# Splitting each substep's matmuls on TensorE into a high part and a delayed low part, with separate release semaphores for the two operand rings

A Trainium2 kernel in raw Bass, reviewed for correctness before it was run.

## The reference

~~~python
import numpy as np
import jax
import jax.numpy as jnp
def _softmax(x, axis=-1):
    return jax.nn.softmax(x, axis=axis)
def _gelu(x):
    return jax.nn.gelu(x, approximate=True)
def _silu(x):
    return jax.nn.silu(x)
def _sigmoid(x):
    return jax.nn.sigmoid(x)
def _layernorm(x, axis=-1, eps=1e-05):
    m = jnp.mean(x, axis=axis, keepdims=True)
    v = jnp.var(x, axis=axis, keepdims=True)
    return (x - m) / jnp.sqrt(v + eps)
def _scatter_add(tgt, idx, src, axis=0):
    return tgt.at[idx].add(src)
def _segment_sum(src, seg, n):
    return jax.ops.segment_sum(src, seg, n)
kernel_name = 'mk_adj_preln_d4_adj_r2_2ba728'
def setup_inputs(seed: int=0):
    np.random.seed(seed)
    _w = jnp.asarray
    def _rec_inputs():
        import jax
        import jax.numpy as jnp
        _gk = jax.random.key(seed)
        x = -0.0005207 + 1.001 * jax.random.normal(jax.random.fold_in(_gk, 1), (4096, 128), jnp.float32)
        _a = jax.random.bernoulli(jax.random.fold_in(_gk, 2), 0.00390625, (4096, 4096))
        _a = jnp.logical_or(_a, jnp.eye(4096, dtype=bool))
        _af = _a.astype(jnp.float32)
        _af = _af * jax.random.uniform(jax.random.fold_in(_gk, 3), (4096, 4096), jnp.float32, 0.05, 1)
        adj = _af
        return (x, adj)
    x, adj = _rec_inputs()
    def _L0_gnn_setup():
        import jax, jax.numpy as jnp
        import numpy as np
        N = 8192
        IN_DIM = 128
        OUT_DIM = 128
        def _message(X, A, W):
            deg = jnp.sum(A, axis=1, keepdims=True)
            A_norm = A / jnp.where(deg > 0, deg, 1.0)
            return A_norm @ X @ W
        key = jax.random.key(seed)
        k1, k2, k3, k4 = jax.random.split(key, 4)
        X = jax.random.normal(k1, (N, IN_DIM), dtype=jnp.float32)
        A = jax.random.uniform(k2, (N, N), dtype=jnp.float32)
        W_in = jax.random.normal(k3, (IN_DIM, OUT_DIM), dtype=jnp.float32) / np.sqrt(IN_DIM)
        W_out = jax.random.normal(k4, (IN_DIM, OUT_DIM), dtype=jnp.float32) / np.sqrt(IN_DIM)
        return {'X': X, 'A': A, 'W_in': W_in, 'W_out': W_out}
    _L0_gnn_all = _L0_gnn_setup()
    _L0_gnn_in = {k: v for k, v in _L0_gnn_all.items() if k in ('W_in', 'W_out')}
    del _L0_gnn_all
    def _L1_gnn_setup():
        import jax, jax.numpy as jnp
        import numpy as np
        N = 8192
        U = 128
        AVG_DEGREE = 32
        key = jax.random.key(seed)
        kx, ka, kw = jax.random.split(key, 3)
        x = jax.random.normal(kx, (N, U), dtype=jnp.float32)
        adj = (jax.random.uniform(ka, (N, N)) < AVG_DEGREE / N).astype(jnp.float32)
        W = jax.random.normal(kw, (U, U), dtype=jnp.float32) * 0.05
        b = jnp.zeros((U,), dtype=jnp.float32)
        return {'x': x, 'adj': adj, 'W': W, 'b': b}
    _L1_gnn_all = _L1_gnn_setup()
    _L1_gnn_in = {k: v for k, v in _L1_gnn_all.items() if k in ('W', 'b')}
    del _L1_gnn_all
    def _L2_gnn_setup():
        import jax, jax.numpy as jnp
        import numpy as np
        N = 4096
        F = 128
        U = 128
        EDGE_P = 0.002
        def adj_norm(adj):
            a_hat = adj + jnp.eye(adj.shape[0], dtype=adj.dtype)
            d_inv_sqrt = jax.lax.rsqrt(jnp.sum(a_hat, axis=-1))
            return a_hat * d_inv_sqrt[:, None] * d_inv_sqrt[None, :]
        key = jax.random.key(seed)
        k1, k2, k3 = jax.random.split(key, 3)
        a = (jax.random.uniform(k1, (N, N)) < EDGE_P).astype(jnp.float32)
        adj = jnp.maximum(a, a.T)
        x = jax.random.normal(k2, (N, F), dtype=jnp.float32)
        W = jax.random.normal(k3, (F, U), dtype=jnp.float32) * 0.05
        b = jnp.zeros((U,), dtype=jnp.float32)
        return {'x': x, 'adj': adj, 'W': W, 'b': b}
    _L2_gnn_all = _L2_gnn_setup()
    _L2_gnn_in = {k: v for k, v in _L2_gnn_all.items() if k in ('W', 'b')}
    del _L2_gnn_all
    def _L3_gnn_setup():
        import jax, jax.numpy as jnp
        import numpy as np
        N = 8192
        C = 128
        F = 128
        key = jax.random.key(seed)
        k1, k2, k3, k4 = jax.random.split(key, 4)
        X = jax.random.normal(k1, (N, C), dtype=jnp.float32)
        adj = jax.random.uniform(k2, (N, N), dtype=jnp.float32)
        W = jax.random.normal(k3, (C, F), dtype=jnp.float32) * 0.05
        b = jax.random.normal(k4, (F,), dtype=jnp.float32) * 0.05
        return {'X': X, 'adj': adj, 'W': W, 'b': b}
    _L3_gnn_all = _L3_gnn_setup()
    _L3_gnn_in = {k: v for k, v in _L3_gnn_all.items() if k in ('W', 'b')}
    del _L3_gnn_all
    return {'x': x, 'adj': adj, 'L0_gnn_W_in': _L0_gnn_in['W_in'], 'L0_gnn_W_out': _L0_gnn_in['W_out'], 'L1_gnn_W': _L1_gnn_in['W'], 'L1_gnn_b': _L1_gnn_in['b'], 'L2_gnn_W': _L2_gnn_in['W'], 'L2_gnn_b': _L2_gnn_in['b'], 'L3_gnn_W': _L3_gnn_in['W'], 'L3_gnn_b': _L3_gnn_in['b']}
def reference(x, adj, L0_gnn_W_in, L0_gnn_W_out, L1_gnn_W, L1_gnn_b, L2_gnn_W, L2_gnn_b, L3_gnn_W, L3_gnn_b):
    import jax
    import jax.numpy as jnp
    def _L0_gnn_ref(X, A, W_in, W_out):
        import jax, jax.numpy as jnp
        import numpy as np
        N = 8192
        IN_DIM = 128
        OUT_DIM = 128
        def _message(X, A, W):
            deg = jnp.sum(A, axis=1, keepdims=True)
            A_norm = A / jnp.where(deg > 0, deg, 1.0)
            return A_norm @ X @ W
        X_in = _message(X, A, W_in)
        X_out = _message(X, A.T, W_out)
        return X_in + X_out
    def _L1_gnn_ref(x, adj, W, b):
        import jax, jax.numpy as jnp
        import numpy as np
        N = 8192
        U = 128
        AVG_DEGREE = 32
        adj = jax.lax.stop_gradient(adj)
        neigh1 = adj @ x
        x1 = jax.nn.swish(neigh1 @ W + b)
        neigh2 = adj @ x1
        x2 = jax.nn.swish(neigh2 @ W + b)
        return x2
    def _L2_gnn_ref(x, adj, W, b):
        import jax, jax.numpy as jnp
        import numpy as np
        N = 4096
        F = 128
        U = 128
        EDGE_P = 0.002
        def adj_norm(adj):
            a_hat = adj + jnp.eye(adj.shape[0], dtype=adj.dtype)
            d_inv_sqrt = jax.lax.rsqrt(jnp.sum(a_hat, axis=-1))
            return a_hat * d_inv_sqrt[:, None] * d_inv_sqrt[None, :]
        adj_n = adj_norm(adj)
        h = adj_n @ x
        h = h @ W + b
        return jax.nn.relu(h)
    def _L3_gnn_ref(X, adj, W, b):
        import jax, jax.numpy as jnp
        import numpy as np
        N = 8192
        C = 128
        F = 128
        adj_hat = adj + jnp.eye(adj.shape[0], dtype=adj.dtype)
        d_inv_sqrt = 1.0 / jnp.sqrt(jnp.sum(adj_hat, axis=1))
        adj_norm = adj_hat * d_inv_sqrt[:, None] * d_inv_sqrt[None, :]
        out = adj_norm @ (X @ W) + b
        return jax.nn.relu(out)
    h = jnp.maximum(_layernorm(x, axis=-1), 0.0)
    x = x + _L0_gnn_ref(h, adj, L0_gnn_W_in, L0_gnn_W_out)
    h = jnp.maximum(_layernorm(x, axis=-1), 0.0)
    x = x + _L1_gnn_ref(h, adj, L1_gnn_W, L1_gnn_b)
    h = jnp.maximum(_layernorm(x, axis=-1), 0.0)
    x = x + _L2_gnn_ref(h, adj, L2_gnn_W, L2_gnn_b)
    h = jnp.maximum(_layernorm(x, axis=-1), 0.0)
    x = x + _L3_gnn_ref(h, adj, L3_gnn_W, L3_gnn_b)
    return x
_drawn_inputs = setup_inputs
def setup_inputs(seed=0):
    import zlib
    import numpy as np
    out = dict(_drawn_inputs(seed))
    spreads = {'L1_gnn_b': (0.0, 0.1), 'L2_gnn_b': (0.0, 0.531)}
    factors = {'L3_gnn_b': 7.403}
    for name, (base, spread) in spreads.items():
        noise = np.random.default_rng([zlib.crc32(name.encode()), seed]).standard_normal(out[name].shape)
        drawn = base * np.exp(spread * noise) if base else spread * noise
        out[name] = jnp.asarray(drawn.astype(out[name].dtype))
    for name, factor in factors.items():
        out[name] = (out[name] * factor).astype(out[name].dtype)
    return out
~~~

## The kernel before

This version passed the check below.

Parts that the change does not touch are left out, as marked.

~~~python
from contextlib import ExitStack
import concourse.bass as bass
from concourse import mybir
F32 = mybir.dt.float32
F32R = mybir.dt.float32r
ALU = mybir.AluOpType
ACT = mybir.ActivationFunctionType
AX_X = mybir.AxisListType.X
P = 128
EPS = 1e-5
def build_gnn_stack(nc, x, adj, adj_t, w_in, w_out, w1, b1, w2, b2, w3, b3, out):
    NB, D = x.shape[1], x.shape[2]
    assert D == P and NB == 32
    GB = 4
    GW = GB * P
    CB = 2 * GB
    CW = CB * P
    NG = NB // CB
    NQ = NB // GB
    NS = NB
    SWEEPS = 4
    TAIL = 4
    RING = 6
    RING0 = 8
    RAWS = 10
    RAWS1 = 14
    S0 = 2 * NG * NB
    ctx = ExitStack()
    with ctx:
        def sb(name, shape, dt=F32):
            return ctx.enter_context(nc.sbuf_tensor(name, shape, dt))
        def sem(name):
            return ctx.enter_context(nc.semaphore(name))
        x_sb = sb("x_sb", [P, NB, D])
        h_hi = [sb(f"h_hi{i}", [P, NB, D], F32R) for i in range(2)]
        h_lo = [sb(f"h_lo{i}", [P, NB, D], F32R) for i in range(2)]
        raw = sb("raw", [P, RAWS, CW])
        a_hi = sb("a_hi", [P, RING, CW], F32R)
        a_lo = sb("a_lo", [P, RING, CW], F32R)
        acc = sb("acc", [P, 2, NG - 1, CW])
        prod_t = sb("prod_t", [P, 2, GW])
        w_sb = sb("w_sb", [P, 5, D])
        b_sb = sb("b_sb", [P, 3, D])
        ident = sb("ident", [P, P])
        deg_part = sb("deg_part", [P, 2, NB, NG])
        deg = sb("deg", [P, 4, 2, CB])
        deg_sum = sb("deg_sum", [P, NB])
        inv = sb("inv", [P, 2, CB])
        d_isqrt = sb("d_isqrt", [P, NB])
        zt = sb("zt", [P, GW])
        act_raw = sb("act_raw", [P, GW])
        stats = sb("stats", [P, GB, 6])
        mv = sb("mv", [P, GB, 2])
# ... lines 54 to 59 left out
        minus_half = sb("minus_half", [P, 1])
        newton = sb("newton", [P, 3, GB])
        banks = [ctx.enter_context(nc.psum_tensor(f"bank{i}", [P, GW], F32)) for i in range(8)]
        run_ps = (banks[0:2], banks[2:4], banks[4:6])
        z_ps = banks[6:8]
        quarter_ps = (z_ps[1], banks[0])
        stats0 = zt[:, 0:6 * NB].rearrange("p (b s) -> p b s", s=6)
        mv0 = zt[:, 256:256 + 2 * NB].rearrange("p (b s) -> p b s", s=2)
        std0, rstd0, bias0 = (zt[:, 384 + i * NB:384 + (i + 1) * NB] for i in range(3))
        x_in = [sem(f"x_in{i}") for i in range(NG + 1)]
        const_in = sem("const_in")
        ident_made = sem("ident_made")
        eps_made = sem("eps_made")
        tile_in = [sem(f"tile_in{i}") for i in range(RAWS1)]
        stats0_ready = sem("stats0_ready")
        mv0_ready = sem("mv0_ready")
        std0_ready = sem("std0_ready")
        rstd0_ready = sem("rstd0_ready")
        bias0_ready = sem("bias0_ready")
        sub_hi = sem("sub_hi")
        sub_lo = sem("sub_lo")
        sub_used = sem("sub_used")
        part_copied = sem("part_copied")
        part_added = sem("part_added")
        prod_ready = sem("prod_ready")
        tail_ready = sem("tail_ready")
        z_ready = sem("z_ready")
        z_free = sem("z_free")
        zt_ready = sem("zt_ready")
        silu_ready = sem("silu_ready")
        scaled_ready = sem("scaled_ready")
        x_upd = sem("x_upd")
        stats_ready = sem("stats_ready")
        mv_ready = sem("mv_ready")
        std_ready = sem("std_ready")
        rstd_ready = sem("rstd_ready")
        newton_done = sem("newton_done")
        lnscale_ready = sem("lnscale_ready")
        lnbias_ready = sem("lnbias_ready")
        act_ready = sem("act_ready")
        h_hi_ready = sem("h_hi_ready")
        h_ready = sem("h_ready")
        deg_step = sem("deg_step")
# ... lines 103 to 105 left out
        runs = []
        seq = []
        step_end = []
        run_end = []
        for b in range(NG):
            for kind in range(2):
                for d in range(b + 1, NG):
                    runs.append((kind, d, b))
                    seq += [(len(runs) - 1, kind, d, b * CB + i, i == 0, i == CB - 1) for i in range(CB)]
                    run_end.append(len(seq) - 1)
            runs += [(0, b, b), (1, b, b)]
            for c in range(b, NG):
                for kind in range(2):
                    seq += [(len(runs) - 2 + kind, kind, b, c * CB + i, c == b and i == 0, c == NG - 1 and i == CB - 1)
                            for i in range(CB)]
            run_end += [len(seq) - 1 - CB, len(seq) - 1]
            step_end.append(len(seq) - 1)
        assert len(seq) == S0
        def run_of(kind, b):
            return runs.index((kind, b, b))
        def drained(r):
            first = sum(b == 0 for _, _, b in runs[:r + 1])
            return 2 * first, 2 * (r + 1 - first)
        order = {1: [(g, k0, k0 + CB) for g in range(3) for k0 in (0, CB)] + [(g, k0, k0 + CB) for k0 in (2 * CB, 3 * CB)
                                                                            for g in range(3)] + [(3, 0, NB)]}
        for sweep in (2, 3, 4):
            order[sweep] = [(0, 0, 3 * CB), (1, 0, 3 * CB), (0, 3 * CB, NB), (1, 3 * CB, NB), (2, 0, NB), (3, 0, NB)]
        pair_of = {(1, 0): 2, (1, 1): 0, (1, 2): 1, (1, 3): 2}
        for sweep in (2, 3, 4):
            for g in range(NG):
                pair_of[sweep, g] = (sweep - 2 + g) % 3
        passes = []
        for sweep in range(1, SWEEPS + 1):
            for g, k0, k1 in order[sweep]:
                passes += [(sweep, g, k) for k in range(k0, k1)]
        assert len(passes) == SWEEPS * NG * NS
        n_of = {what: S0 + i for i, what in enumerate(passes)}
        bank_before = {}
        for sweep in range(1, SWEEPS + 1):
            for g in range(NG):
                starts = [what for what in passes if what[2] == 0 and pair_of[what[:2]] == pair_of[sweep, g]
                          and n_of[what] < n_of[sweep, g, 0]]
                bank_before[sweep, g] = starts[-1][:2] if starts else None
        substeps = [(adj if kind else adj_t, d, k) for _, kind, d, k, _, _ in seq]
        substeps += [(adj_t, g, k) for _, g, k in passes]
        raw_place = [n % RAWS if n < S0 else (n - S0) % RAWS1 for n in range(len(substeps))]
        sub_place = [n % RING0 if n < S0 else (n - S0) % RING for n in range(len(substeps))]
        raw_before, sub_before, landed = [], [], []
        raw_last, sub_last, transfers = {}, {}, [0] * RAWS1
        for n in range(len(substeps)):
            raw_before.append(raw_last.get(raw_place[n]))
            raw_last[raw_place[n]] = n
            sub_before.append(sub_last.get(sub_place[n]))
            sub_last[sub_place[n]] = n
            transfers[raw_place[n]] += 16
            landed.append(transfers[raw_place[n]])
        def sub_raw(n):
            i = raw_place[n]
            return raw[:, i, :] if i < RAWS else acc[:, (i - RAWS) % 2, (i - RAWS) // 2, :]
        def partial(kind, d, half):
            return prod_t[:, half, :] if d == 0 else acc[:, kind, d - 1, half * GW:(half + 1) * GW]
        def split(ring, features, n):
            i = sub_place[n]
# ... lines 169 to 171 left out
            return features[:, k:k + CB, :].rearrange("p b f -> p (b f)")
        def sub_hi_of(n):
            return split(a_hi, h_hi[1], n)
        def sub_lo_of(n):
            return split(a_lo, h_lo[1], n)
        PLUS_AHEAD = 5
# ... lines 178 to 183 left out
        NORMED = 4
        FIRST = [(b, b + GB // 2) for b in range(0, CB, GB // 2)] + [(GB * q, GB * q + GB) for q in range(2, NQ)]
# ... lines 186 to 189 left out
        LN_BEFORE = {0: 0, 2: NQ, 3: 2 * NQ}
        SET_OF = {-1: 0, 0: 1, 1: 0, 2: 1, 3: 0}
        W_OF = {1: 2, 2: 2, 3: 3, 4: 4}
        B_OF = {1: 0, 2: 0, 3: 1, 4: 2}
# ... lines 194 to 210 left out
        PASS_WEIGHTS = places({1: 1, 2: 1, 3: 1, 4: 1})
        PASS_PROD = places({1: 3, 2: 3, 3: 3, 4: 3})
        PASS_Z = places({1: 5, 2: 5, 3: 6, 4: 5})
        PASS_SILU = places({1: 8, 2: 7})
        PASS_SCALE = places({3: 5})
        PASS_STATS = places({2: 8, 3: 8})
        PASS_AFFINE = places({2: 11, 3: 11})
        PASS_HI = places({1: 8, 2: 15, 3: 15})
        PASS_LO = places({1: 9, 2: 16, 3: 16})
        DRAIN = {run_end[r] + 7 - 3 * (runs[r][2] >= 2) + half: (r, half) for r in range(len(runs)) for half in range(2)}
        ROW_WEIGHTS, ROW_ADD = {}, {}
        COL_WEIGHTS, COL_ADD = {}, {}
        DEGREES = {step_end[b] + (9, 9, 6, 8)[b]: b for b in range(NG)}
# ... lines 224 to 229 left out
        STATS = {step_end[b] + at: 2 * b + half for b, half, at in
                 ((0, 0, 30), (0, 1, 50), (1, 0, 29), (1, 1, 38), (2, 0, 25), (2, 1, 35), (3, 0, 38), (3, 1, 50))}
        STD = {step_end[b] + at: 2 * b + half for b, half, at in
               ((0, 0, 35), (0, 1, 55), (1, 0, 33), (1, 1, 42), (2, 0, 29), (2, 1, 39), (3, 0, 42), (3, 1, 54))}
        AFFINE = {step_end[b] + at: 2 * b + half for b, half, at in
                  ((0, 0, 36), (0, 1, 56), (1, 0, 34), (1, 1, 43), (2, 0, 30), (2, 1, 40), (3, 0, 43), (3, 1, 55))}
        RELU = {step_end[b] + at: 2 * b + half for b, half, at in
                ((0, 0, 40), (0, 1, 60), (1, 0, 37), (1, 1, 46), (2, 0, 33), (2, 1, 43), (3, 0, 46), (3, 1, 58))}
        LO = {step_end[b] + at: 2 * b + half for b, half, at in
              ((0, 0, 41), (0, 1, 61), (1, 0, 38), (1, 1, 47), (2, 0, 34), (2, 1, 44), (3, 0, 47), (3, 1, 59))}
        DSQ = (S0 + 64, S0 + 67, S0 + 70)
        FIRST_STATS = {24: 4, 36: 5, 50: 6, 64: 7, 77: 8, 90: 9}
        FIRST_STD = {28: 4, 40: 5, 54: 6, 68: 7, 81: 8, 94: 9}
        FIRST_AFFINE = {29: 4, 41: 5, 55: 6, 69: 7, 82: 8, 95: 9}
        FIRST_RELU = {32: 4, 44: 5, 58: 6, 71: 7, 84: 8, 97: 9}
        FIRST_HI = {0: 1, 2: 2, 3: 3}
        FIRST_LO = {0: 1, 2: 2, 3: 3, 33: 4, 45: 5, 59: 6, 72: 7, 85: 8, 98: 9}
        def banks_of(sweep, g):
            return run_ps[pair_of[sweep, g]]
        LOAD_X = {16: 2, 36: 3, 62: 4}
        LOAD_W = {72 + 3 * i: i for i in range(5)}
        LOAD_B = {87 + 3 * i: i for i in range(3)}
        def act_blocks(b0, b1):
            return act_raw[:, :].rearrange("p (b f) -> p b f", b=GB)[:, b0 % GB:b0 % GB + b1 - b0, :]
        block = ctx.enter_context(nc.Block())
        @block.sync
        def _(sp):
# ... lines 257 to 259 left out
            def load(n):
                source, g, k = substeps[n]
                tile = source[g, k // 2, :, k % 2, :]
                if raw_before[n] is not None:
                    sp.wait_ge(sub_lo, raw_before[n] + 1)
                elif n >= S0:
                    sp.wait_ge(z_ready, (z_col(1, 1), z_col(1, 1), z_row(2, 1), z_col(2, 1))[raw_place[n] - RAWS] + 1)
                sp.dma_start(sub_raw(n), tile).then_inc(tile_in[raw_place[n]], 16)
            load_x(0)
            load_x(1)
            for n in range(RAWS):
                load(n)
            weights = (w_in, w_out, w1, w2, w3)
            biases = (b1, b2, b3)
            for n in range(RAWS, len(substeps)):
                load(n)
                if n in LOAD_X:
                    load_x(LOAD_X[n])
                if n in LOAD_W:
                    i = LOAD_W[n]
                    sp.dma_start(w_sb[:, i, :], weights[i]).then_inc(const_in, 16)
                if n in LOAD_B:
                    i = LOAD_B[n]
# ... lines 283 to 293 left out
        def _(pool):
# ... lines 295 to 300 left out
            def first_norm(i):
                b0, b1 = FIRST[i]
                for n in range(b0, b1):
                    last = pool.tensor_scalar(act_raw[:, n % GB * D:(n % GB + 1) * D], x_sb[:, n, :], mv0[:, n, 0:1],
                                             rstd0[:, n:n + 1], ALU.subtract, ALU.mult)
                last.then_inc(act_ready, 1)
            for i in range(1, NORMED):
                pool.wait_ge(rstd0_ready, chain_n(i) + 1)
                if i > 1:
                    pool.wait_ge(h_ready, i - 1)
                first_norm(i)
            for sweep in (2, 3):
                for q in range(NQ):
                    n = LN_BEFORE[sweep] + q
                    pool.wait_ge(mv_ready, n + 1)
                    pool.tensor_tensor(std[:, :], mv[:, :, 1], eps_sb[:, :].to_broadcast([P, GB]), ALU.add)\
                        .then_inc(std_ready, 1)
                    pool.wait_ge(std_ready, n + 1)
                    pool.tensor_tensor(rstd[:, :], std[:, :], minus_half[:, :].to_broadcast([P, GB]), ALU.pow)\
                        .then_inc(rstd_ready, 1)
        @block.scalar
        def _(act):
            act.wait_ge(eps_made, 1)
            act.activation(table_warm[:, :], eps_sb[:, :], ACT.Sqrt)
            def hi(n, accum=None):
                act.wait_ge(tile_in[raw_place[n]], landed[n])
                if n in plus_cols:
                    act.wait_ge(plus_ready, plus_n[n] + 1)
                if sub_before[n] is not None:
                    act.wait_ge(sub_used, sub_before[n] + 1)
                if accum is None:
                    act.activation(sub_hi_of(n), sub_raw(n), ACT.Copy).then_inc(sub_hi, 1)
                else:
                    act.activation(sub_hi_of(n), sub_raw(n), ACT.Copy, accum_out=accum).then_inc(sub_hi, 1)
            def first_std(i):
                blocks = slice(FIRST[i][0], FIRST[3 if i == 2 else i][1])
                act.wait_ge(mv0_ready, chain_n(i) + 1)
                act.activation(std0[:, blocks], mv0[:, blocks, 1], ACT.Sqrt, bias=eps_sb[:, 0:1]).then_inc(std0_ready, 1)
            def ln_std(q):
                n = LN_BEFORE[0] + q
                act.wait_ge(mv_ready, n + 1)
                act.activation(std[:, :], mv[:, :, 1], ACT.Sqrt, bias=eps_sb[:, 0:1]).then_inc(std_ready, 1)
            def split_hi(sweep, q):
                m = split_n(sweep, q)
                act.wait_ge(act_ready, m + 1)
                act.activation(h_hi[SET_OF[sweep]][:, GB * q:GB * q + GB, :],
                               act_raw[:, :].rearrange("p (b f) -> p b f", b=GB), ACT.Copy).then_inc(h_hi_ready, 1)
            def first_hi(i):
                b0, b1 = FIRST[i]
                act.wait_ge(act_ready, i + 1)
                act.activation(h_hi[0][:, b0:b1, :], act_blocks(b0, b1), ACT.Relu).then_inc(h_hi_ready, 1)
            def first_relu(i):
                b0, b1 = FIRST[i]
                act.wait_ge(bias0_ready, i - NORMED + 1)
                act.wait_ge(h_ready, i)
                for n in range(b0, b1):
                    last = act.activation(act_raw[:, n % GB * D:(n % GB + 1) * D], x_sb[:, n, :], ACT.Relu,
                                          bias=bias0[:, n:n + 1], scale=rstd0[:, n:n + 1])
                last.then_inc(act_ready, 1)
                act.wait_ge(act_ready, i + 1)
                act.activation(h_hi[0][:, b0:b1, :], act_blocks(b0, b1), ACT.Copy).then_inc(h_hi_ready, 1)
            def ln_relu(sweep, q):
                act.wait_ge(lnbias_ready, LN_BEFORE[sweep] + q + 1)
                act.wait_ge(h_ready, split_n(sweep, q))
                for b in range(GB):
                    last = act.activation(act_raw[:, b * D:(b + 1) * D], x_sb[:, GB * q + b, :], ACT.Relu,
                                          bias=lnbias[:, b:b + 1], scale=lnscale[:, b:b + 1])
                last.then_inc(act_ready, 1)
                split_hi(sweep, q)
            def copy_partial(r, half):
                kind, d, _ = runs[r]
                act.wait_ge(sub_used, run_end[r] + 1)
                if d == 0 and kind == 1:
                    act.wait_ge(z_ready, z_row(0, half) + 1)
                act.activation(partial(kind, d, half), run_ps[r % 3][half][:, :], ACT.Copy).then_inc(part_copied, 1)
            def prod_out(sweep, g, half):
                act.wait_ge(sub_used, n_of[sweep, g, NB - 1] + 1)
                act.wait_ge(z_ready, z_of(sweep, 2 * g + half) - 1)
                act.activation(prod_t[:, half, :], banks_of(sweep, g)[half][:, :], ACT.Copy).then_inc(prod_ready, 1)
            def scale_z(sweep, q):
                act.wait_ge(z_ready, z_of(sweep, q) + 1)
# ... lines 382 to 384 left out
                for b in range(GB):
                    last = act.activation(zt[:, b * D:(b + 1) * D], z_ps[q % 2][:, b * D:(b + 1) * D], ACT.Copy,
                                          scale=d_isqrt[:, GB * q + b:GB * q + b + 1])
                last.then_inc(scaled_ready, 1)
            def silu(sweep, q):
                act.wait_ge(zt_ready, z_of(sweep, q) - 16 + 1)
# ... lines 391 to 395 left out
            def first_layer(n):
# ... lines 397 to 400 left out
                if n in FIRST_RELU:
                    first_relu(FIRST_RELU[n])
                if n in DRAIN and runs[DRAIN[n][0]][2] == 0:
                    copy_partial(*DRAIN[n])
                if n in STD:
# ... lines 406 to 413 left out
            first_std(1)
            for n in range(S0):
                _, kind, d, k, _, _ = seq[n]
                hi(n, deg_part[:, 1 - kind, k, d:d + 1])
                if n == 0:
                    first_std(2)
                first_layer(n)
            for n in range(S0, len(substeps)):
                hi(n)
                first_layer(n)
# ... lines 424 to 435 left out
                        ln_relu(sweep, q)
            act.wait_ge(tail_ready, 1)
            act.wait_ge(z_ready, z_of(SWEEPS, NQ - 2) - 1)
            act.activation(prod_t[:, 0, :], banks_of(SWEEPS, NG - 1)[0][:, :], ACT.Copy).then_inc(prod_ready, 1)
            act.wait_ge(tail_ready, 2)
            act.wait_ge(z_ready, z_of(SWEEPS, NQ - 1) - 1)
            for quarter in range(2):
                cols = slice(quarter * GW // 2, (quarter + 1) * GW // 2)
                act.activation(prod_t[:, 1, cols], banks_of(SWEEPS, NG - 1)[1][:, cols], ACT.Copy).then_inc(prod_ready, 1)
        @block.vector
        def _(dve):
            def plus(n):
                block = sub_raw(n)[:, plus_cols[n]]
                if plus_n[n] == 0:
                    dve.wait_ge(ident_made, 2)
                dve.wait_ge(tile_in[raw_place[n]], landed[n])
                dve.tensor_tensor(block, block, ident[:, :], ALU.add).then_inc(plus_ready, 1)
            def lo(n):
                if n + PLUS_AHEAD in plus_cols:
                    plus(n + PLUS_AHEAD)
                dve.wait_ge(sub_hi, n + 1)
                dve.tensor_tensor(sub_lo_of(n), sub_raw(n), sub_hi_of(n).bitcast(F32), ALU.subtract).then_inc(sub_lo, 1)
            def first_bn(b0, b1):
                for b in range(b0, b1):
                    last = dve.bn_stats(stats0[:, b, :], x_sb[:, b, :])
                return last
            def first_aggr(i, b0, b1):
                dve.wait_ge(stats0_ready, chain_n(i) + 1)
                for b in range(b0, b1):
                    last = dve.bn_aggr(mv0[:, b, :], stats0[:, b, :])
                last.then_inc(mv0_ready, 1)
            def first_stats(i):
                b0, b1 = FIRST[i]
                dve.wait_ge(x_in[b0 // CB + 1], 16)
                first_bn(b0, b1).then_inc(stats0_ready, 1)
                first_aggr(i, b0, b1)
            def first_rstd(i, b0, b1):
                dve.wait_ge(std0_ready, chain_n(i) + 1)
                dve.reciprocal(rstd0[:, b0:b1], std0[:, b0:b1]).then_inc(rstd0_ready, 1)
            def first_affine(i):
                blocks = slice(*FIRST[i])
                first_rstd(i, *FIRST[i])
                dve.wait_ge(rstd0_ready, chain_n(i) + 1)
                dve.scalar_tensor_tensor(out=bias0[:, blocks], in0=mv0[:, blocks, 0], scalar=-1.0, in1=rstd0[:, blocks],
                                         op0=ALU.mult, op1=ALU.mult).then_inc(bias0_ready, 1)
            def first_norm(i):
                b0, b1 = FIRST[i]
                for n in range(b0, b1):
                    last = dve.tensor_scalar(act_raw[:, n % GB * D:(n % GB + 1) * D], x_sb[:, n, :], mv0[:, n, 0:1],
                                             rstd0[:, n:n + 1], ALU.subtract, ALU.mult)
                last.then_inc(act_ready, 1)
            def first_lo(i):
                b0, b1 = FIRST[i]
                dve.wait_ge(h_hi_ready, i + 1)
                if i < NORMED:
                    dve.scalar_tensor_tensor(out=h_lo[0][:, b0:b1, :], in0=act_blocks(b0, b1), scalar=0.0,
                                             in1=h_hi[0][:, b0:b1, :].bitcast(F32), op0=ALU.max, op1=ALU.subtract)\
                       .then_inc(h_ready, 1)
                else:
                    dve.tensor_tensor(h_lo[0][:, b0:b1, :], act_blocks(b0, b1), h_hi[0][:, b0:b1, :].bitcast(F32),
                                      ALU.subtract).then_inc(h_ready, 1)
            def split_lo(sweep, q):
                dst = SET_OF[sweep]
                dve.wait_ge(h_hi_ready, split_n(sweep, q) + 1)
                dve.tensor_tensor(h_lo[dst][:, GB * q:GB * q + GB, :],
                                  act_raw[:, :].rearrange("p (b f) -> p b f", b=GB),
                                  h_hi[dst][:, GB * q:GB * q + GB, :].bitcast(F32), ALU.subtract).then_inc(h_ready, 1)
            def ln_stats(sweep, q):
                n = LN_BEFORE[sweep] + q
                for b in range(GB):
                    last = dve.bn_stats(stats[:, b, :], x_sb[:, GB * q + b, :])
                last.then_inc(stats_ready, 1)
                dve.wait_ge(stats_ready, n + 1)
                for b in range(GB):
                    last = dve.bn_aggr(mv[:, b, :], stats[:, b, :])
                last.then_inc(mv_ready, 1)
            def ln_affine(sweep, q):
                n = LN_BEFORE[sweep] + q
# ... lines 514 to 538 left out
            def degrees(b):
                dve.wait_ge(sub_hi, step_end[b] + 1)
                link(dve.tensor_reduce(deg[:, 0, :, :], deg_part[:, :, CB * b:CB * b + CB, :], AX_X, ALU.add))
                link(dve.tensor_scalar(deg[:, 1, :, :], deg[:, 0, :, :], 0.0, None, ALU.max))
                link(dve.tensor_scalar(deg[:, 2, :, :], deg[:, 0, :, :], 0.0, None, ALU.is_le))
                link(dve.tensor_tensor(deg[:, 3, :, :], deg[:, 1, :, :], deg[:, 2, :, :], ALU.add))
                link(dve.reciprocal(inv[:, :, :], deg[:, 3, :, :]))
            def add_partial(r, half):
                kind, d, _ = runs[r]
                part = partial(kind, d, half)
                dve.wait_ge(sub_used, run_end[r] + 1)
                dve.wait_ge(part_copied, drained(len(runs) - 1)[0])
                if drained(r)[1] > 2:
                    dve.wait_ge(part_added, drained(r)[1] - 2 + half)
                dve.tensor_tensor(part, run_ps[r % 3][half][:, :], part, ALU.add).then_inc(part_added, 1)
            def add_scaled(zi, half, block0, which):
                dve.wait_ge(z_ready, zi + 1)
                if zi > 0:
                    dve.wait_ge(z_free, zi)
                for b in range(GB):
                    last = dve.scalar_tensor_tensor(out=x_sb[:, block0 + b, :], in0=z_ps[half][:, b * D:(b + 1) * D],
                                                    scalar=inv[:, which, half * GB + b:half * GB + b + 1],
                                                    in1=x_sb[:, block0 + b, :], op0=ALU.mult, op1=ALU.add)
                last.then_inc(z_free, 1)
            def z_out(sweep, q):
                zi = z_of(sweep, q)
# ... lines 565 to 594 left out
            def first_layer(n):
# ... lines 596 to 599 left out
                if n in FIRST_AFFINE:
                    first_affine(FIRST_AFFINE[n])
                if n in DRAIN and runs[DRAIN[n][0]][2] > 0:
                    add_partial(*DRAIN[n])
                if n in DEGREES:
# ... lines 605 to 618 left out
                if n == DSQ[0]:
                    link(dve.tensor_reduce(deg_sum[:, :], deg_part[:, 0, :, :], AX_X, ALU.add))
                    dve.tensor_scalar(d_isqrt[:, :], deg_sum[:, :], 1.0, None, ALU.add).then_inc(dsq_ready, 1)
                if n == DSQ[2]:
                    dve.wait_ge(dsq_ready, 2)
# ... lines 624 to 638 left out
            first_aggr(2, 4, 8)
            for n in range(S0):
                lo(n)
                if n == 0:
                    first_rstd(2, 4, 8)
                first_layer(n)
            for n in range(S0, len(substeps)):
                lo(n)
                first_layer(n)
# ... lines 648 to 656 left out
                    ln_affine(*PASS_AFFINE[n])
                if n in PASS_LO:
                    split_lo(*PASS_LO[n])
            z_out(SWEEPS, NQ - 2)
            for quarter in range(2):
                zi = z_of(SWEEPS, NQ - 1)
                blocks = slice(GB * NQ - GB + 2 * quarter, GB * NQ - GB + 2 * quarter + 2)
                cols = slice(quarter * GW // 2, (quarter + 1) * GW // 2)
                dve.wait_ge(z_ready, zi + 1 + quarter)
                if quarter == 0:
                    dve.wait_ge(x_upd, 3 * NQ - 1)
                for b in (2 * quarter, 2 * quarter + 1):
                    ins = dve.scalar_tensor_tensor(out=zt[:, b * D:(b + 1) * D], in0=quarter_ps[quarter][:, b * D:(b + 1) * D],
                                                   scalar=d_isqrt[:, GB * NQ - GB + b:GB * NQ - GB + b + 1],
                                                   in1=b_sb[:, B_OF[SWEEPS], :], op0=ALU.mult, op1=ALU.add)
                ins.then_inc(zt_ready, 1)
                dve.wait_ge(zt_ready, zi - 16 + 1 + quarter)
                dve.scalar_tensor_tensor(out=x_sb[:, blocks, :], in0=zt[:, cols].rearrange("p (b f) -> p b f", b=2),
                                         scalar=0.0, in1=x_sb[:, blocks, :], op0=ALU.max, op1=ALU.add).then_inc(x_upd, 1)
        @block.tensor
        def _(pe):
            def products(n, hi_w, lo_w, bank, start, stop):
                hi_a, lo_a = sub_hi_of(n), sub_lo_of(n)
                pe.wait_ge(sub_hi, n + 1)
                for weights in (hi_w, lo_w):
                    for half in range(2):
                        pe.matmul(bank[half][:, :], weights, hi_a[:, half * GW:(half + 1) * GW],
                                  start=start and weights is hi_w, stop=False)
                pe.wait_ge(sub_lo, n + 1)
                for half in range(2):
                    last = pe.matmul(bank[half][:, :], hi_w, lo_a[:, half * GW:(half + 1) * GW], start=False, stop=stop)
                last.then_inc(sub_used, 1)
            def tail_products(n, hi_w, lo_w, bank, half, stop):
                cols = slice(half * GW, (half + 1) * GW)
                pe.wait_ge(sub_hi, n + 1)
                for weights in (hi_w, lo_w):
                    pe.matmul(bank[half][:, :], weights, sub_hi_of(n)[:, cols], start=False, stop=False)
                pe.wait_ge(sub_lo, n + 1)
                last = pe.matmul(bank[half][:, :], hi_w, sub_lo_of(n)[:, cols], start=False, stop=stop)
                if stop:
                    last.then_inc(tail_ready, 1)
            def weight_product(zi, half, src, w):
                if zi >= 2:
                    pe.wait_ge(z_free if zi < 18 else zt_ready, zi - 1 if zi < 18 else zi - 2 - 16 + 1)
                for b in range(GB):
                    last = pe.matmul(z_ps[half][:, b * D:(b + 1) * D], src[:, b * P:(b + 1) * P], w_sb[:, w, :],
                                     start=True, stop=True)
                last.then_inc(z_ready, 1)
            def first_layer(n):
                if n in ROW_WEIGHTS:
                    b, half = ROW_WEIGHTS[n]
                    if b == 0:
                        if half == 0:
                            pe.wait_ge(const_in, 16 * 8)
                        pe.wait_ge(part_copied, drained(run_of(0, b))[0] - 1 + half)
                    else:
                        pe.wait_ge(part_added, drained(run_of(0, b))[1] - 1 + half)
                    weight_product(z_row(b, half), half, partial(0, b, half), 0)
                if n in COL_WEIGHTS:
                    b, half = COL_WEIGHTS[n]
                    if b == 0:
                        pe.wait_ge(part_copied, drained(run_of(1, b))[0] - 1 + half)
                    else:
                        pe.wait_ge(part_added, drained(run_of(1, b))[1] - 1 + half)
                    weight_product(z_col(b, half), half, partial(1, b, half), 1)
            def finish(sweep, g, half):
                pe.wait_ge(prod_ready, prod_of(sweep, 2 * g + half) + 1)
                weight_product(z_of(sweep, 2 * g + half), half, prod_t[:, half, :], W_OF[sweep])
            def finish_quarter(quarter):
                zi = z_of(SWEEPS, NQ - 1)
                pe.wait_ge(prod_ready, prod_of(SWEEPS, NQ - 1) + 1 + quarter)
                if quarter == 0:
                    pe.wait_ge(zt_ready, zi - 2 - 16 + 1)
                for b in (2 * quarter, 2 * quarter + 1):
                    last = pe.matmul(quarter_ps[quarter][:, b * D:(b + 1) * D], prod_t[:, 1, b * P:(b + 1) * P],
                                     w_sb[:, W_OF[SWEEPS], :], start=True, stop=True)
                last.then_inc(z_ready, 1)
            for n in range(S0):
                r, _, _, k, first, last = seq[n]
                if first and r >= 3:
                    copied, added = drained(r - 3)
                    pe.wait_ge(part_copied, copied)
                    if added:
                        pe.wait_ge(part_added, added)
                if n <= step_end[0]:
                    for i, (b0, _) in enumerate(FIRST):
                        if k == b0:
                            pe.wait_ge(h_ready, i + 1)
                products(n, h_hi[0][:, k, :], h_lo[0][:, k, :], run_ps[r % 3], first, last)
                first_layer(n)
            for n in range(S0, len(substeps) - TAIL):
                sweep, g, k = passes[n - S0]
                src = SET_OF[sweep - 1]
                if k == 0:
                    if bank_before[sweep, g] is None:
                        pe.wait_ge(part_added, drained(len(runs) - 3 + g)[1])
                    else:
                        bs, bg = bank_before[sweep, g]
                        pe.wait_ge(prod_ready, prod_of(bs, 2 * bg + 1) + 1)
                if g == 0 and k % GB == 0:
                    pe.wait_ge(h_ready, split_n(sweep - 1, k // GB) + 1)
                products(n, h_hi[src][:, k, :], h_lo[src][:, k, :], banks_of(sweep, g), k == 0, k == NB - 1)
                first_layer(n)
                if n in PASS_WEIGHTS:
                    sweep, q = PASS_WEIGHTS[n]
                    finish(sweep, q // 2, q % 2)
            bank = banks_of(SWEEPS, NG - 1)
            hi_set, lo_set = h_hi[SET_OF[SWEEPS - 1]], h_lo[SET_OF[SWEEPS - 1]]
            for half in range(2):
                for s in range(NS - TAIL, NS):
                    tail_products(n_of[SWEEPS, NG - 1, s], hi_set[:, s, :], lo_set[:, s, :], bank, half, s == NS - 1)
                    if half == 1 and s == NS - TAIL // 2 - 1:
                        finish(SWEEPS, NG - 1, 0)
            for quarter in range(2):
                finish_quarter(quarter)
_INS = ['x', 'adj', 'L0_gnn_W_in', 'L0_gnn_W_out', 'L1_gnn_W', 'L1_gnn_b', 'L2_gnn_W', 'L2_gnn_b',
        'L3_gnn_W', 'L3_gnn_b']
_BLOCKS = 32
def _tiled(a):
    n = a.shape[0]
    return a.reshape(n // 256, 2, 128, n // 1024, 1024).transpose(3, 0, 2, 1, 4)
def kernel(**inputs):
    import numpy as _np
    import concourse.bacc as _bacc
    from concourse import mybir as _mybir
    from concourse.bass_utils import run_bass_kernel_spmd as _run
    laid = {}
    for name in _INS:
# ... lines 785 to 790 left out
        else:
            laid[name] = a
    nc = _bacc.Bacc("TRN2", target_bir_lowering=False, num_devices=1)
    arrays, args = {}, []
    for name in laid:
        a = _np.ascontiguousarray(laid[name])
        arrays[f"in_{name}_dram"] = a
        args.append(nc.dram_tensor(f"in_{name}_dram", a.shape, _mybir.dt.from_np(a.dtype), kind="ExternalInput").ap())
    args.append(nc.dram_tensor("out_0_dram", (128, _BLOCKS, 128), _mybir.dt.float32, kind="ExternalOutput").ap())
    build_gnn_stack(nc, *args)
    r = _run(nc, [arrays], core_ids=[0])
    got = _np.asarray(r.results[0]["out_0_dram"]).reshape(128, _BLOCKS, 128)
    return _np.ascontiguousarray(got.transpose(1, 0, 2).reshape(_BLOCKS * 128, 128))
~~~

## The change

Each adjacency tile is split into a high part made by ScalarE and a low remainder made by VectorE. The change issues the four high matmuls of substep n before the two low matmuls of substep n-1, so TensorE need not stand waiting for the subtraction that has just begun. A new semaphore `hi_used` releases the high ring as soon as the high matmuls finish. VectorE takes over the `sub_used` wait before it writes the low ring again. The first eight substeps keep the old order, and a last `lo_products` call closes the pipeline before the tail.

~~~diff
--- before.py
+++ after.py
@@ -24,8 +24,9 @@
     RING0 = 8
     RAWS = 10
     RAWS1 = 14
     S0 = 2 * NG * NB
+    LO_BEHIND = 8
     ctx = ExitStack()
     with ctx:
         def sb(name, shape, dt=F32):
             return ctx.enter_context(nc.sbuf_tensor(name, shape, dt))
@@ -77,8 +78,9 @@
         rstd0_ready = sem("rstd0_ready")
         bias0_ready = sem("bias0_ready")
         sub_hi = sem("sub_hi")
         sub_lo = sem("sub_lo")
+        hi_used = sem("hi_used")
         sub_used = sem("sub_used")
         part_copied = sem("part_copied")
         part_added = sem("part_added")
         prod_ready = sem("prod_ready")
@@ -326,9 +328,9 @@
                 act.wait_ge(tile_in[raw_place[n]], landed[n])
                 if n in plus_cols:
                     act.wait_ge(plus_ready, plus_n[n] + 1)
                 if sub_before[n] is not None:
-                    act.wait_ge(sub_used, sub_before[n] + 1)
+                    act.wait_ge(hi_used, sub_before[n] + 1)
                 if accum is None:
                     act.activation(sub_hi_of(n), sub_raw(n), ACT.Copy).then_inc(sub_hi, 1)
                 else:
                     act.activation(sub_hi_of(n), sub_raw(n), ACT.Copy, accum_out=accum).then_inc(sub_hi, 1)
@@ -453,8 +455,10 @@
             def lo(n):
                 if n + PLUS_AHEAD in plus_cols:
                     plus(n + PLUS_AHEAD)
                 dve.wait_ge(sub_hi, n + 1)
+                if sub_before[n] is not None:
+                    dve.wait_ge(sub_used, sub_before[n] + 1)
                 dve.tensor_tensor(sub_lo_of(n), sub_raw(n), sub_hi_of(n).bitcast(F32), ALU.subtract).then_inc(sub_lo, 1)
             def first_bn(b0, b1):
                 for b in range(b0, b1):
                     last = dve.bn_stats(stats0[:, b, :], x_sb[:, b, :])
@@ -674,19 +678,36 @@
                 dve.scalar_tensor_tensor(out=x_sb[:, blocks, :], in0=zt[:, cols].rearrange("p (b f) -> p b f", b=2),
                                          scalar=0.0, in1=x_sb[:, blocks, :], op0=ALU.max, op1=ALU.add).then_inc(x_upd, 1)
         @block.tensor
         def _(pe):
-            def products(n, hi_w, lo_w, bank, start, stop):
-                hi_a, lo_a = sub_hi_of(n), sub_lo_of(n)
+            def operands(n):
+                if n < S0:
+                    r, _, _, k, first, last = seq[n]
+                    return h_hi[0][:, k, :], h_lo[0][:, k, :], run_ps[r % 3], first, last
+                sweep, g, k = passes[n - S0]
+                src = SET_OF[sweep - 1]
+                return h_hi[src][:, k, :], h_lo[src][:, k, :], banks_of(sweep, g), k == 0, k == NB - 1
+            def hi_products(n):
+                hi_w, lo_w, bank, start, _ = operands(n)
                 pe.wait_ge(sub_hi, n + 1)
                 for weights in (hi_w, lo_w):
                     for half in range(2):
-                        pe.matmul(bank[half][:, :], weights, hi_a[:, half * GW:(half + 1) * GW],
-                                  start=start and weights is hi_w, stop=False)
+                        last = pe.matmul(bank[half][:, :], weights, sub_hi_of(n)[:, half * GW:(half + 1) * GW],
+                                         start=start and weights is hi_w, stop=False)
+                last.then_inc(hi_used, 1)
+            def lo_products(n):
+                hi_w, _, bank, _, stop = operands(n)
                 pe.wait_ge(sub_lo, n + 1)
                 for half in range(2):
-                    last = pe.matmul(bank[half][:, :], hi_w, lo_a[:, half * GW:(half + 1) * GW], start=False, stop=stop)
+                    last = pe.matmul(bank[half][:, :], hi_w, sub_lo_of(n)[:, half * GW:(half + 1) * GW],
+                                     start=False, stop=stop)
                 last.then_inc(sub_used, 1)
+            def products(n):
+                hi_products(n)
+                if n > LO_BEHIND:
+                    lo_products(n - 1)
+                if n < LO_BEHIND:
+                    lo_products(n)
             def tail_products(n, hi_w, lo_w, bank, half, stop):
                 cols = slice(half * GW, (half + 1) * GW)
                 pe.wait_ge(sub_hi, n + 1)
                 for weights in (hi_w, lo_w):
@@ -731,9 +752,9 @@
                     last = pe.matmul(quarter_ps[quarter][:, b * D:(b + 1) * D], prod_t[:, 1, b * P:(b + 1) * P],
                                      w_sb[:, W_OF[SWEEPS], :], start=True, stop=True)
                 last.then_inc(z_ready, 1)
             for n in range(S0):
-                r, _, _, k, first, last = seq[n]
+                r, _, _, k, first, _ = seq[n]
                 if first and r >= 3:
                     copied, added = drained(r - 3)
                     pe.wait_ge(part_copied, copied)
                     if added:
@@ -741,26 +762,26 @@
                 if n <= step_end[0]:
                     for i, (b0, _) in enumerate(FIRST):
                         if k == b0:
                             pe.wait_ge(h_ready, i + 1)
-                products(n, h_hi[0][:, k, :], h_lo[0][:, k, :], run_ps[r % 3], first, last)
+                products(n)
                 first_layer(n)
             for n in range(S0, len(substeps) - TAIL):
                 sweep, g, k = passes[n - S0]
-                src = SET_OF[sweep - 1]
                 if k == 0:
                     if bank_before[sweep, g] is None:
                         pe.wait_ge(part_added, drained(len(runs) - 3 + g)[1])
                     else:
                         bs, bg = bank_before[sweep, g]
                         pe.wait_ge(prod_ready, prod_of(bs, 2 * bg + 1) + 1)
                 if g == 0 and k % GB == 0:
                     pe.wait_ge(h_ready, split_n(sweep - 1, k // GB) + 1)
-                products(n, h_hi[src][:, k, :], h_lo[src][:, k, :], banks_of(sweep, g), k == 0, k == NB - 1)
+                products(n)
                 first_layer(n)
                 if n in PASS_WEIGHTS:
                     sweep, q = PASS_WEIGHTS[n]
                     finish(sweep, q // 2, q % 2)
+            lo_products(len(substeps) - TAIL - 1)
             bank = banks_of(SWEEPS, NG - 1)
             hi_set, lo_set = h_hi[SET_OF[SWEEPS - 1]], h_lo[SET_OF[SWEEPS - 1]]
             for half in range(2):
                 for s in range(NS - TAIL, NS):
~~~

## The check

The check is the build for the chip, then a run in the instruction-level simulator with its race detector on. The run must end, and the outputs must be finite and agree with the reference within bounds. The ways it can end:

A. it passes
B. a data race: two accesses to the same memory (SBUF, PSUM or DRAM) that nothing orders, a PSUM bank conflict among them
C. a semaphore race: a wait that different increments can meet, or an increment or clear that is not ordered with a wait and can change what the wait sees
D. deadlock or hang: instructions wait on each other for ever, whether the build finds the cycle, the simulator stops, or the run times out
E. NaN or inf turns up in an output or on the way
F. wrong values: finite, but they differ from the reference by more than the check allows
G. a read of memory that was never written or still holds another tile's data, or an access out of bounds
H. the build refuses the kernel: no space, an operand or instruction that the hardware rules do not allow, or a check of the builder such as low-precision accumulation
I. the chip stops the program with an error

## The review, before the run

**Substep coverage.** For n < 8, `products` issues hi(n) and lo(n). At n = 8 it issues hi(8) only, and from n = 9 it issues hi(n) and lo(n-1). `lo_products(len(substeps) - TAIL - 1)` issues the last one. Every low part is issued once and in order, so `sub_used` ≥ m+1 still means substep m is finished. The tail increments neither ring semaphore. The largest wait there is len-6 and both counts reach len-4. Safe.

**PSUM groups.** lo(n-1) now lands after hi(n), which may open a new group with `start=True`. Consecutive runs use different pairs: r5→r6 is 2→0, r7→r8 is 1→2, and r19→(1,0) is 1→2. The pass transitions also always change pair. No `start` clears an unfinished group. Safe.

**Deadlock over the delayed low part.** At `k == 0`, PE waits on `prod_ready` or `part_added` before it issues lo(n-1). A hang needs the earlier user of that pair to end at n-1. Relative to S0:
- (1,3) starts at 96, and its predecessor ended at 79.
- (2,3) starts at 224, after 183.
- (3,3) starts at 352, after 311.
- (4,3) starts at 480, after 439.

First-layer runs leave at least eight substeps; r9 starts at 120 and r6 ended at 103. If the omitted `places` counts from a pass's last substep, `PASS_WEIGHTS` at +1 follows the products call that issues the needed low part. Probably safe.

**Low ring `a_lo`.** VectorE writes it and PE reads it. The new `dve.wait_ge(sub_used, sub_before[n] + 1)` orders reuse. Safe.

**`raw`.** The load waits on `sub_lo`, which follows both readers. Unchanged and safe.

**High ring `a_hi`: the least trusted place.** ScalarE writes a slot in `hi(n)`. It has two readers: PE's high matmuls, and VectorE, whose subtraction in `lo` takes `sub_hi_of(n).bitcast(F32)` as its second input.

The old wait on `sub_used` covered both readers, because PE raised it only after `pe.wait_ge(sub_lo, n + 1)`. The new wait, `act.wait_ge(hi_used, sub_before[n] + 1)`, covers PE only. `hi_products` waits on `sub_hi` and never on `sub_lo` of its own substep.

Other paths that might order VectorE's read before the overwrite:
- Through PE, steady first layer: `sub_before` is n-8. hi(n-8) on PE follows lo(n-10), so only VectorE's lo(n-10) is known to be done.
- Through the raw ring: `load(n)` waits on `sub_lo` for `raw_before`, which is n-10 with RAWS = 10. This again covers lo(n-10).
- After S0 the sub ring is 6 and the raw ring 14. PE implies lo(n-8) and raw implies lo(n-14), while lo(n-6) is needed.

Both paths fall two substeps short.

The startup gives a concrete pair. hi(8) against lo(0) happens to be ordered: `first_rstd(2, 4, 8)` follows lo(0), then Pool's `first_norm(2)`, then ScalarE's `first_hi(2)`.

hi(9) rewrites slot 1. It waits for `hi_used` ≥ 2, which PE raises before `lo_products(1)`. Raw slot 9 has no earlier user. `first_hi(3)` reaches back through `h_ready` ≥ 2 only to `first_lo(1)`, which follows lo(0). Nothing shown puts lo(1) before hi(9).

The Trainium skill's architecture page says engines run in parallel and synchronise only through semaphores. VectorE may well be ahead in time, but that is not an order. A wait in `hi` on `sub_lo` ≥ `sub_before[n] + 1` would close it.

**Slots 6 and 7 in `h_hi[1]`/`h_lo[1]`.** The shown schedule rewrites blocks 16 and above from n = 272. By then `hi_used` ≥ 267 implies lo(264), past the last users 254 and 255. Safe if the omitted `split` lines place these slots there.

**Numerics.** The terms are the same and only the accumulation order changes. No concern.

Chances: A 9%, B 80%, C 2%, D 5%, E 0.5%, F 2%, G 0.5%, H 0.5%, I 0.5%.
Forecast: B.

## The result

The version failed with a data race.

~~~text
RaceCondition: Single-core race (core 0)
WRITE(a_hi) without proper synchronization with prior op READ(a_hi) which is DVE instruction #25, but this WRITE is only synchronized with DVE instructions through #24.
Prior Instruction I-4617 : DVE TensorTensor wait:S[sub_hi]>=2 out=[dt.float32r@a_lo_set+1024:[[6144, 128], [1, 1024]]] in=[dt.float32@raw_set+1024:[[10240, 128], [1, 1024]], dt.float32@a_hi_set+1024:[[6144, 128], [1, 1024]]] op=AluOpType.subtract  update:S[sub_lo]++1
Current Instruction I-1733 : ACT Activation wait:S[hi_used]>=2 out=[dt.float32r@a_hi_set+1024:[[6144, 128], [1, 1024]], dt.float32@deg_part_set+134:[[256, 128], [1, 1]]] in=[dt.float32@raw_set+9216:[[10240, 128], [1, 1024]], 0, 1, 0] func=ActivationFunctionType.Copy  update:S[sub_hi]++1
~~~

## The repair

A later version passed the same check. Against the failing version:

~~~diff
--- before.py
+++ after.py
@@ -323,18 +323,19 @@
         @block.scalar
         def _(act):
             act.wait_ge(eps_made, 1)
             act.activation(table_warm[:, :], eps_sb[:, :], ACT.Sqrt)
             def hi(n, accum=None):
                 act.wait_ge(tile_in[raw_place[n]], landed[n])
                 if n in plus_cols:
                     act.wait_ge(plus_ready, plus_n[n] + 1)
                 if sub_before[n] is not None:
+                    act.wait_ge(sub_lo, sub_before[n] + 1)
                     act.wait_ge(hi_used, sub_before[n] + 1)
                 if accum is None:
                     act.activation(sub_hi_of(n), sub_raw(n), ACT.Copy).then_inc(sub_hi, 1)
                 else:
                     act.activation(sub_hi_of(n), sub_raw(n), ACT.Copy, accum_out=accum).then_inc(sub_hi, 1)
             def first_std(i):
                 blocks = slice(FIRST[i][0], FIRST[3 if i == 2 else i][1])
                 act.wait_ge(mv0_ready, chain_n(i) + 1)
                 act.activation(std0[:, blocks], mv0[:, blocks, 1], ACT.Sqrt, bias=eps_sb[:, 0:1]).then_inc(std0_ready, 1)
~~~

## Why

**The fault.** A slot of `a_hi` has two readers. TensorE's high matmuls read it, and VectorE reads it in `lo`, where `sub_hi_of(n).bitcast(F32)` is the second input of the subtraction. ScalarE may write the slot again only when both are done.

Before the change, ScalarE waited with `act.wait_ge(sub_used, sub_before[n] + 1)`. TensorE raised `sub_used` for a substep only after `pe.wait_ge(sub_lo, n + 1)` for that same substep. One wait therefore covered both readers, the second one through TensorE.

The change put `act.wait_ge(hi_used, sub_before[n] + 1)` in its place. `hi_products(n)` waits on `sub_hi` and raises `hi_used`; it never waits on `sub_lo` of its own substep. The new semaphore speaks for TensorE's read alone.

**The message, counted out.**
- The prior instruction waits `S[sub_hi]>=2`, and `lo(n)` waits for `n + 1`, so it is `lo(1)`. Its offset 1024 is slot 1 of tiles `CW = 1024` wide.
- The current instruction reads `raw` at 9216, which is slot 9, and writes `deg_part` at 134 = 128 + 1·4 + 2. That is kind 0, `k` = 1, `d` = 2.
- `seq` holds `d` = 1 at substeps 0 to 7 and `d` = 2 from 8, so this is `hi(9)`. With `RING0 = 8` it takes slot 9 mod 8 = 1, and it waits `hi_used` ≥ 2.

In the first eight substeps TensorE issues hi(0), lo(0), hi(1), lo(1). The second increment of `hi_used` comes after `lo_products(0)`, so it proves `sub_lo` ≥ 1 and no more.

Raw slot 9 has no earlier user, so `load(9)` does not wait on `sub_lo`. `first_hi(3)` leads through Pool's `h_ready` ≥ 2 back to `first_lo(1)`, which VectorE issues between `lo(0)` and `lo(1)`. This fits "through #24" with `lo(1)` as #25; the numbering itself is not printed, so the identity of #24 is a reading.

**Later trips (arithmetic, not run).** By the order of its products alone, in the steady first layer hi(n-8) on TensorE follows only lo(n-10), and `load(n)` proves only lo(n-10). From substep `S0` + 6 on, TensorE's products prove lo(n-8) while the ring needs lo(n-6). A substep in `plus_cols` has one more path. `plus(n)` runs at the head of `lo(n - 5)`, so `plus_ready` proves lo(n-6), which is enough for either ring. ScalarE's other waits on VectorE order some further substeps: `first_relu(4)`, called after hi(32), waits for `bias0_ready`, which VectorE raises after lo(29), so lo(25) is done before hi(33). Substep 9 cannot have that path, since it would have ordered `lo(1)`.

**The repair.** Its one line, `act.wait_ge(sub_lo, sub_before[n] + 1)`, makes ScalarE wait for the subtraction that last read the slot. In the code shown only `lo` raises `sub_lo`, once per substep and in order, so a count of `m + 1` means that substep m's subtraction is finished.

This is a cure: a real wait on the missing reader, at every trip that reuses a slot. The repaired version passed the same check.

The wait on `hi_used` stays and is still needed, because VectorE's `lo` does not wait for TensorE's high matmuls of its own substep. VectorE's `sub_used` wait guards `a_lo` and has no part in this fault. Nor has the reordering of high and low matmuls in itself.

**Not settled.** The checker reported one pair, so how many later trips would also have been reported is unknown. Whether the new overlap saves time is not shown.

## On a chip

It could do harm on a chip. If VectorE fell behind, `lo(1)` would subtract substep 9's high part from substep 1's raw tile and leave finite wrong low parts. This rests on the code and on the Trainium skill's page "Trainium Architecture — The Big Picture", by which engines are ordered only by semaphores; ScalarE has several copies to do between `first_hi(3)` and `hi(9)`, so VectorE may well win in practice, and no chip run is shown.

## The review in hindsight

The review was right in letter, buffer and pair. The deciding step was to list the readers of `a_hi` and ask which of them the new semaphore speaks for: "The old wait on `sub_used` covered both readers" and "The new wait ... covers PE only". It then counted the remaining paths, found them short, and worked out `hi(9)` against `lo(1)` on slot 1, the pair that the tool reported. Its proposed wait on `sub_lo` ≥ `sub_before[n] + 1` is the line of the repair.

One real gap: for the later trips its list of other orderings leaves out ScalarE's other waits on VectorE, `plus_ready` among them. `hi` waits on it for substeps in `plus_cols`, and `plus(n)` follows lo(n-6) on VectorE, which is enough to order those substeps. "Both paths fall two substeps short" is true of the two paths named in the steady first layer, but by the review's own count the raw path after `S0` is eight short, and the sentence does not describe every trip. The forecast did not depend on it.

## What to carry to other kernels

When one release semaphore is split into finer ones, list every reader of each buffer and check that each reader is still covered by some wait before the buffer is written again. A semaphore raised late in a chain may carry a second engine's completion with it, and an earlier signal from the same engine may lose that. Count what the new increment proves against what the ring depth needs, both at start-up and in the steady state.
